# A change to a kernel

A Trainium2 kernel in raw Bass. Each change is traced through the code before it is run; then its result is given, and at the end why.

## The inputs

From the reference program:

~~~python
kernel_name = 'mk_gnn_preln_d4_gnn_r8_20fe96'
~~~

The reference program's inputs, by name, type and shape:

~~~text
x: float32 [6250, 128]
src: int32 [106250]
dst: int32 [106250]
L0_gnn_mlp_w1: float32 [256, 64]
L0_gnn_mlp_b1: float32 [64]
L0_gnn_mlp_w2: float32 [64, 1]
L0_gnn_mlp_b2: float32 [1]
L0_gnn_conv_w: float32 [128, 128]
L0_gnn_conv_b: float32 [128]
L1_gnn_W1: float32 [128, 256]
L1_gnn_b1: float32 [256]
L1_gnn_W2: float32 [256, 128]
L1_gnn_b2: float32 [128]
L2_gnn_Wm1: float32 [128, 256]
L2_gnn_bm1: float32 [256]
L2_gnn_Wm2: float32 [256, 128]
L2_gnn_bm2: float32 [128]
L2_gnn_Wn1: float32 [256, 256]
L2_gnn_bn1: float32 [256]
L2_gnn_Wn2: float32 [256, 128]
L2_gnn_bn2: float32 [128]
L3_gnn_W0: float32 [128, 128]
L3_gnn_b0: float32 [128]
L3_gnn_W1: float32 [128, 128]
L3_gnn_b1: float32 [128]
L3_gnn_W2: float32 [128, 128]
L3_gnn_b2: float32 [128]
~~~

## The kernel

This version passes the check below. Parts that the changes do not touch are left out, as marked.

~~~python
import concourse.bass as bass
from concourse import mybir
from contextlib import ExitStack
P = 128
N = 6250
E = 106250
D = 128
MH = 64
HID = 256
EPS = 1e-5
WIN_SHIFT = 7
NW = -(-N // P)
CB = 5
NC = -(-NW // CB)
NB = NC * CB
CN = CB * P
T = -(-E // P)
TC = -(-T // P)
TPAD = TC * P
STEPS = T + NW - 1
S = 4
RING = 6
# ... lines 23 to 25 left out
KEYS = 4
NORMS = 4
GROUPS = -(-STEPS // S)
# ... lines 29 to 34 stand in the diff
EARLIER = len(SETS) - 1
# ... lines 36 to 38 left out
RUN = 1024
RUN_TILES = RUN // P
RUNS = -(-E // RUN)
SLOTS = RUNS - 1
RA = RUNS // S
COLS = RUNS * RUN_TILES
# ... lines 45 to 56 left out
def after(eng, sem, value):
    if value > 0:
        eng.wait_ge(sem, value)
def pipeline(count, stages):
    for at in range(count + max(lag for lag, _ in stages)):
        for lag, stage in stages:
            if 0 <= at - lag < count:
                stage(at - lag)
class Own:
    def __init__(self, eng, sem):
        self.eng, self.sem, self.n = eng, sem, 0
    def done(self, instruction):
        instruction.then_inc(self.sem, 1)
        self.n += 1
    def wait(self):
        self.eng.wait_ge(self.sem, self.n)
def build(nc, a, out):
    f32, i32, bf16, f16 = mybir.dt.float32, mybir.dt.int32, mybir.dt.bfloat16, mybir.dt.float16
    ALU, ACT, AX = mybir.AluOpType, mybir.ActivationFunctionType, mybir.AxisListType
    ENG = mybir.EngineType
    table = nc.dram_tensor("table", (NB * P, MH + D), f32, kind="Internal").ap()
    h_rows = nc.dram_tensor("h_rows", (GROUPS, P, S * D), f32, kind="Internal").ap()
    low_list = nc.dram_tensor("low_list", (KPAD, P), bf16, kind="Internal").ap()
    edge_list = [nc.dram_tensor(n, (TPAD, P), i32, kind="Internal").ap() for n in ("src_list", "dst_list")]
    key_list = nc.dram_tensor("key_list", (KPAD, P), f32, kind="Internal").ap()
    adj = nc.dram_tensor("adj", (BLOCKS * P << ROW_BITS, 1), f16, kind="Internal").ap()
    adj_rows = adj.rearrange("(w p r) o -> w p (r o)", p=P, r=1 << ROW_BITS)
    with ExitStack() as ctx, ExitStack() as early:
        def sb(name, shape, dt=f32, at=ctx):
            return at.enter_context(nc.sbuf_tensor(name, shape, dt))
        def sem(name):
            return ctx.enter_context(nc.semaphore(name))
        x = sb("x", [P, NB, D])
        acc = sb("acc", [P, NB, D])
# ... lines 91 to 97 left out
        ident = sb("ident", [P, P])
# ... lines 99 to 102 left out
        room = spare_sum[:, :, :].rearrange("p c j -> p (c j)").bitcast(f32)
# ... lines 104 to 111 stand in the diff
        w_up2 = sb("w_L2_gnn_Wn1", [P, 2, HID])
        w_down = {n: sb("w_" + n, [P, 2, D]) for n in ("L1_gnn_W2", "L2_gnn_Wm2", "L2_gnn_Wn2")}
        b_row = {n: sb("b_" + n, [P, D]) for n in ("L0_gnn_conv_b", "L1_gnn_b2", "L2_gnn_bm2", "L2_gnn_bn2",
                                                   "L3_gnn_b0", "L3_gnn_b1", "L3_gnn_b2")}
        b_col = {n: sb("b_" + n, [P, 2]) for n in ("L1_gnn_b1", "L2_gnn_bm1", "L2_gnn_bn1")}
        b_mlp1 = sb("b_mlp1", [P, MH])
        w_mlp2 = sb("w_mlp2", [P, MH])
        b_mlp2 = sb("b_mlp2", [P, 1])
        half_b2 = sb("half_b2", [P, 1])
        src_of = sb("src_of", [P, KPAD], i32, early)
        local_dst = sb("local_dst", [P, KPAD], f32, early)
        window_of = sb("window_of", [P, KPAD], i32, early)
        weight = sb("weight", [P, KPAD], f32, early)
        tile_of = sb("tile_of", [P, TC], i32, early)
        h = sb("h", [P, NB, D], f32, early)
        dst_mlp = sb("dst_mlp", [P, NB, PARTS, MH], bf16, early)
        key = sb("key", [P, KPAD], f32, early)
        key_row = sb("key_row", [P, KEYS, S, P], f32, early)
        chunk_of = sb("chunk_of", [P, KPAD], f32, early)
# ... lines 131 to 145 left out
        ones = sb("ones", [P, P], f32, early)
# ... lines 147 to 153 left out
        rest = sb("rest", [P, 2, S], f32, early)
        weight_parts = sb("weight_parts", [P, 2, S, PARTS + 1], bf16, early)
        logit = sb("logit", [P, 2, S], f32, early)
        tanh_half = sb("tanh_half", [P, 2, S], f32, early)
# ... lines 158 to 176 stand in the diff
            onehot = sb("onehot", [P, SUMS, S, P], f32, turned)
# ... lines 178 to 201 left out
        stats_d = sb("stats_d", [P, nc.vector.BN_STATS_DIM])
# ... lines 203 to 212 stand in the diff
        ps_onehot_t = ps[:, 0:2 * BANK].bitcast(bf16).rearrange("p (r n) -> p r n", r=2)[:, :, 0:S * P].rearrange(
            "p r (s e) -> p r s e", s=S)
        ps_mlp = ps[:, 4 * BANK:6 * BANK].rearrange("p (r s m) -> p r s m", r=2, m=MH)
# ... lines 216 to 232 stand in the diff
        ps_down = ps[:, 5 * BANK:5 * BANK + D]
        def signals(name):
            return dict(
                fed=sem(name + "_fed"),
                turned=sem(name + "_turned"),
                turned_sb=sem(name + "_turned_sb"),
                multiplied=sem(name + "_multiplied"),
                taken=sem(name + "_taken"),
                written=sem(name + "_written"),
                stored=sem(name + "_stored"),
                variances=sem(name + "_variances"),
                roots=sem(name + "_roots"),
# ... lines 245 to 251 stand in the diff
        UPDATE = dict(kind="update", up=w_up2, up_b=b_col["L2_gnn_bn1"], down=w_down["L2_gnn_Wn2"])
# ... lines 253 to 255 left out
        LAYER = [GCN1, MESSAGE, UPDATE, GCN3A, GCN3B, GCN3C]
# ... lines 257 to 259 left out
        iotas = sem("iotas")
        prep = sem("prep")
        reached_set = sem("reached_set")
        tiles_counted = sem("tiles_counted")
        tile_of_set = sem("tile_of_set")
        steps_in = sem("steps_in")
        rows_f_set = sem("rows_f_set")
# ... lines 267 to 274 stand in the diff
        passed = sem("passed")
# ... lines 276 to 282 left out
        rows_n_set = sem("rows_n_set")
# ... lines 284 to 335 left out
        d_root = sem("d_root")
# ... lines 337 to 344 stand in the diff
            return range(SCATTERS * g // GROUPS, SCATTERS * (g + 1) // GROUPS)
# ... lines 346 to 366 left out
        def _(sp):
# ... lines 368 to 374 stand in the diff
            sp.wait_ge(pads_set, 2)
            for e, name in enumerate(("src", "dst")):
                sp.dma_start(rows_i[0:rest_rows, e, TC - 1, :],
# ... lines 378 to 397 stand in the diff
            sp.wait_ge(zero_set, 1)
            for g in range(GROUPS):
                rows_gathered(sp, g)
                sp.dma_start(h_rows[g].rearrange("p (s d) -> p s d", s=S), rows_0[:, g % RING, :, MH:MH + D]).then_inc(rows_kept[g % RING], 16)
# ... lines 402 to 439 left out
            for b in range(DB - 5, DB):
# ... lines 441 to 447 stand in the diff
        @block.gpsimd
        def _(pool):
            nc.gpsimd.iota(step_iota[:, :], [[1, KPAD]], base=0, channel_multiplier=0,
                           allow_small_or_imprecise_dtypes=True).then_inc(iotas, 1)
            nc.gpsimd.iota(tile_iota[:, :], [[P, TC]], base=0, channel_multiplier=1,
                           allow_small_or_imprecise_dtypes=True).then_inc(iotas, 1)
# ... lines 454 to 469 left out
            nc.gpsimd.affine_select(out=shift[:, :], in_=shift[:, :], compare_op=ALU.not_equal, fill=-1.0, base=1,
                                    pattern=[[-1, P]], channel_multiplier=1).then_inc(iotas, 1)
            nc.gpsimd.iota(dump[:, :], [[1, S]], base=DUMP * P, channel_multiplier=1 << ROW_BITS).then_inc(iotas, 1)
            nc.gpsimd.iota(dump_f[:, :], [[1, S]], base=DUMP * P, channel_multiplier=1 << ROW_BITS,
                           allow_small_or_imprecise_dtypes=True).then_inc(iotas, 1)
            nc.gpsimd.iota(spare_row[:, :, :], [[1, SLOTS], [0, RUN_TILES]], base=SPARE * P, channel_multiplier=0,
# ... lines 476 to 487 stand in the diff
                after(pool, rows_kept[g % RING], 16 * (g // RING))
                for s in range(S):
                    k = g * S + s
                    nc.gpsimd.indirect_dma_start(out=rows_0[:, g % RING, s, :], out_offset=None, in_=table[:, :],
                                                 in_offset=bass.IndirectOffsetOnAxis(ap=src_of[:, k:k + 1], axis=0)).then_inc(gathered[g % RING], 16)
            def scatter(g):
                pool.wait_ge(deduped, g + 1)
                for s in range(S):
                    k = g * S + s
# ... lines 497 to 503 stand in the diff
            for g in range(SCATTERS):
# ... lines 505 to 535 stand in the diff
                nc.scalar.copy(onehot_t[:, g % 2], ps_onehot_t[:, g % 2]).then_inc(e_turned_sb, 1)
# ... lines 537 to 540 left out
            def tanh_group(g):
                act.wait_ge(e_logit, g + 1)
                after(act, e_weight, g - 1)
# ... lines 544 to 550 stand in the diff
            nc.scalar.activation(dinv[:, :, :], dinv[:, :, :], ACT.Sqrt).then_inc(degree_roots, 1)
# ... lines 552 to 601 left out
                    take_root()
# ... lines 603 to 622 stand in the diff
            last.then_inc(nat_turned, 1)
# ... lines 624 to 645 stand in the diff
                    after(pe, p["turned_sb"], i)
                    for b in range(CB):
                        last = nc.tensor.transpose(ps_t[:, b * P:(b + 1) * P], chunk[:, b, :], ident[:, :])
                    last.then_inc(p["turned"], 1)
                def multiply(i):
                    after(pe, p["turned_sb"], i + 1)
                    after(pe, p["taken"], i)
                    for b in range(CB):
                        last = nc.tensor.matmul(ps_out[:, b, :], chunk_t[:, b * P:(b + 1) * P], p["conv"][:, :],
                                                start=True, stop=True)
                    last.then_inc(p["multiplied"], 1)
                pipeline(NC, [(0, turn), (1, multiply)])
# ... lines 658 to 690 left out
            def sum_rows(g):
                pe.wait_ge(onehots, GROUPS + g + 1)
                after(pe, added, (g - SUMS + 1) * S)
                pe.wait_ge(rows_back[g % RING], 16 * (g // RING + 1))
                for s in range(S):
                    last = nc.tensor.matmul(products[:, g % SUMS, s, :], onehot[:, g % SUMS, s, :], rows[:, g % RING, s, :],
# ... lines 697 to 705 stand in the diff
            pipeline(GROUPS, [(4, sum_degrees), (1, dst_half), (0, turn_onehots)])
# ... lines 707 to 769 left out
                    last = nc.tensor.matmul(ps_down, source_t[:, 0, :], one["conv"][:, :], start=True, stop=True)
# ... lines 771 to 797 left out
        def _(dve):
            made = [0]
            def link(instruction):
                made[0] += 1
                instruction.then_inc(prep, 1)
                dve.wait_ge(prep, made[0])
# ... lines 804 to 818 stand in the diff
                last = nc.vector.tensor_scalar(reached[:, c, :], step_iota[:, :], last_step[:, c:c + 1], None, ALU.is_gt)
            last.then_inc(reached_set, 1)
            for n in range(EARLIER):
# ... lines 822 to 837 stand in the diff
            dve.wait_ge(nat_changes, 1)
            nc.vector.tensor_scalar(changed[:, :].rearrange("p (h k) -> p h k", h=2), ps_changes, 0.0, None,
                                    ALU.not_equal).then_inc(changed_set, 1)
            of_runs = dst_nat[:, RUN_TILES:COLS].rearrange("p (n t) -> p n t", t=RUN_TILES)
# ... lines 842 to 851 stand in the diff
            nc.vector.tensor_copy(src_i[:, :], src_nat[:, :])
# ... lines 853 to 867 left out
            for k in range(2):
                at = COLS - 1 - (1 - k) * S
# ... lines 870 to 872 left out
            link(nc.vector.scalar_tensor_tensor(src_nat[:, :].rearrange("p (h k) -> p h k", h=2), ps_runs, float(1 << ROW_BITS),
                                                src_nat[:, :].rearrange("p (h k) -> p h k", h=2), ALU.mult, ALU.add))
# ... lines 875 to 893 stand in the diff
                return dinv[:, n, bass.ds(i * CB, CB)].unsqueeze(2).to_broadcast([P, CB, D])
            def row(b, m=D):
                return b[:, :].unsqueeze(1).to_broadcast([P, CB, m])
            def normalize(p, i, own, into):
                dve.sem_inc(passed, 1)
                for b in range(CB):
                    last = nc.vector.bn_stats(stats[:, b, :], x[:, bass.ds(i * CB + b, 1), :].rearrange("p o d -> p (o d)"))
                own.done(last)
                own.wait()
                dve.sem_inc(passed, 1)
                for b in range(CB):
                    last = nc.vector.bn_aggr(moments[:, b, :], stats[:, b, :])
                own.done(last)
                own.wait()
                nc.vector.tensor_scalar(rstd[:, :], moments[:, :, 1], EPS, None, ALU.add).then_inc(p["variances"], 1)
                after(dve, p["roots"], i + 1)
                own.done(nc.vector.reciprocal(rstd[:, :], rstd[:, :]))
                own.wait()
                for b in range(CB):
                    last = nc.vector.tensor_scalar(into[:, b, :], x[:, bass.ds(i * CB + b, 1), :].rearrange("p o d -> p (o d)"),
                                                   moments[:, b, 0:1], rstd[:, b:b + 1], ALU.subtract, ALU.mult)
                own.done(last)
                own.wait()
            def chunks(p, pre_item, post_item):
                own_pre, own_post = Own(dve, p["own_pre"]), Own(dve, p["own_post"])
                def pre_stage(i):
                    pre_item(i, own_pre)
                def post_stage(i):
                    after(dve, p["multiplied"], i + 1)
                    post_item(i, own_post)
                pipeline(NC, [(0, pre_stage), (1, post_stage)])
# ... lines 925 to 949 stand in the diff
# ... lines 950 to 983 left out
            def write_weights(g):
# ... lines 985 to 992 left out
                nc.vector.tensor_tensor(left, now, split[:, :, 0], ALU.subtract).then_inc(splitting, 1)
                dve.wait_ge(splitting, g * 4 + 3)
# ... lines 995 to 1001 stand in the diff
            for part in range(1, PARTS):
                nc.vector.tensor_tensor(deg[:, :, 0], deg[:, :, 0], deg[:, :, part], ALU.add).then_inc(inverses, 1)
                dve.wait_ge(inverses, part)
            both = deg[:, :, 0:PARTS + 1:PARTS].rearrange("p b c -> p c b")
            nc.vector.tensor_scalar(deg_ok[:, :, :], both, 1.0, 0.0, ALU.add, ALU.is_gt)
            nc.vector.tensor_scalar(dinv[:, :, :], both, 1.0, 1e-30, ALU.add, ALU.max).then_inc(inverses, 1)
# ... lines 1008 to 1055 left out
                nc.vector.tensor_tensor(chunk[:, :, :], some(acc, i), inverse(0, i), ALU.mult).then_inc(CONV0["fed"], 1)
# ... lines 1057 to 1071 left out
                nc.vector.tensor_tensor(to[2], table_f[:, :, :], to[1], ALU.subtract).then_inc(CONV0["written"], 1)
# ... lines 1073 to 1186 left out
~~~

## The check

Each version is built for the chip and then run in the instruction-level simulator with its race detector on. The run must end, and the outputs must be finite and agree with the reference within bounds. A version can fail by a data race, a semaphore race, a deadlock, NaN or inf, wrong values, a read of memory that it has not written, or a refusal by the build. The simulator fills memory that was never written with NaN and refuses most reads of bytes that still belong to an earlier tile.

## Change 1, to the kernel above

~~~diff
--- before.py
+++ after.py
@@ -29,6 +29,10 @@
 KPAD = TPAD
 FAR = 1 << 20
 PARTS = 3
+MB = 4
+MC = -(-NW // MB)
+STAT = ((0, 24), (24, NW))
+X_PIECES = ((0, 12), (12, 24), (24, 36), (36, N // P))
 assert KPAD >= GROUPS * S and 1 << WIN_SHIFT == P
 DB = -(-N // P)
 SETS = ((0, 28), (28, 38), (38, 44), (44, 47), (47, DB))
@@ -104,8 +108,23 @@
         chunk = room[:, 0:CN].rearrange("p (b d) -> p b d", b=CB)
         chunk_t = room[:, CN:2 * CN]
         table_f = room[:, 2 * CN:3 * CN].rearrange("p (b d) -> p b d", b=CB)
-        dst_rest, src_mlp = (room[:, 2 * CN + k * CB * MH:2 * CN + (k + 1) * CB * MH].rearrange("p (b m) -> p b m", b=CB)
-                             for k in range(2))
+        node_pre = room[:, 0:2 * MB * D].rearrange("p (r b d) -> p r b d", r=2, b=MB)
+        node_t = room[:, 2 * MB * D:4 * MB * D].rearrange("p (r n) -> p r n", r=2)
+        at = 4 * MB * D
+        dst_rest = room[:, at:at + MB * MH].rearrange("p (b m) -> p b m", b=MB)
+        at += MB * MH
+        node_stats = room[:, at:at + NW * nc.vector.BN_STATS_DIM].rearrange("p (b c) -> p b c", b=NW)
+        at += NW * nc.vector.BN_STATS_DIM
+        node_moments = room[:, at:at + NW * nc.vector.BN_AGGR_DIM].rearrange("p (b c) -> p b c", b=NW)
+        at += NW * nc.vector.BN_AGGR_DIM
+        node_rstd = room[:, at:at + NW]
+        at += NW
+        shift = room[:, at:at + P]
+        at += P
+        upto = room[:, at:at + P // 2].bitcast(bf16)
+        at += P // 2
+        ones_b = room[:, at:at + P // 2].bitcast(bf16)
+        assert at + P // 2 <= DB * P // 2
         w_mlp_cat = sb("w_mlp_cat", [P, 2 * MH])
         w_conv = {n: sb("w_" + n, [P, D]) for n in ("L0_gnn_conv_w", "L3_gnn_W0", "L3_gnn_W1", "L3_gnn_W2")}
         w_up = {n: sb("w_" + n, [P, HID]) for n in ("L1_gnn_W1", "L2_gnn_Wm1")}
@@ -158,19 +177,14 @@
         with ExitStack() as first:
             step_iota = sb("step_iota", [P, KPAD], f32, first)
             window_f = sb("window_f", [P, KPAD], f32, first)
-            shift = sb("shift", [P, P], f32, first)
-            upto = sb("upto", [P, P], bf16, first)
-            rows_n = sb("rows_n", [P, 2, TC, P], f32, first)
+            under_rows = sb("under_rows", [P, RING * S * (MH + D) - 2 * KPAD], f32, first)
+            carried = sb("carried", [P, SLOTS * RUN_TILES], f32, first)
+            spare_row = sb("spare_row", [P, SLOTS, RUN_TILES], f32, first)
+            place_n = sb("place_n", [P, KPAD], i32, first)
+            changed = sb("changed", [P, KPAD], bf16, first)
+            late = sb("late", [P, SLOTS], f32, first)
             src_nat = sb("src_nat", [P, KPAD], f32, first)
-            dst_nat = sb("dst_nat", [P, KPAD], f32, first)
-            changed = sb("changed", [P, KPAD], bf16, first)
-            carried = sb("carried", [P, SLOTS * RUN_TILES], f32, first)
-            late = sb("late", [P, EARLIER, SLOTS], f32, first)
-            spare_row = sb("spare_row", [P, SLOTS, RUN_TILES], f32, first)
-        place_n = step_iota.ap().bitcast(i32)
-        src_i, dst_i = (rows_n[:, e, :, :].rearrange("p c j -> p (c j)").bitcast(i32) for e in range(2))
-        low_i = src_i.rearrange("p (c j) -> p c j", c=TC)
-        low_b = rows_n[:, 1, :, :].rearrange("p c j -> p (c j)").bitcast(bf16)[:, 0:TC * P].rearrange("p (c j) -> p c j", c=TC)
+        dst_nat = weight
         key_rows = src_nat[:, :].rearrange("p (c j) -> p c j", c=TC)
         with ExitStack() as turned:
             rows = sb("rows", [P, RING, S, D], f32, turned)
@@ -203,10 +217,18 @@
         moments_d = sb("moments_d", [P, nc.vector.BN_AGGR_DIM])
         rstd_d = sb("rstd_d", [P, 1])
         zero16 = slot_of[:, :, :].rearrange("p w j -> p (w j)").bitcast(f16)
-        rows_i = h.ap().rearrange("p b d -> p (b d)").bitcast(i32)[:, 0:2 * TC * P].rearrange(
-            "p (e c j) -> p e c j", e=2, c=TC)
-        reached = acc.ap().rearrange("p b d -> p (b d)")[:, 0:TC * KPAD].rearrange("p (c k) -> p c k", c=TC)
-        rows_f = acc.ap().rearrange("p b d -> p (b d)")[:, 0:2 * TC * P].rearrange("p (e c j) -> p e c j", e=2, c=TC)
+        rows_i = key_row.ap().rearrange("p r s e -> p (r s e)").bitcast(i32)[:, 0:2 * TC * P].rearrange("p (e c j) -> p e c j", e=2, c=TC)
+        spot = acc.ap().rearrange("p b d -> p (b d)")
+        REACHED = TC * KPAD // 2
+        reached = spot[:, 0:REACHED].bitcast(bf16).rearrange("p (c k) -> p c k", c=TC)
+        rows_f = spot[:, 0:2 * TC * P].rearrange("p (e c j) -> p e c j", e=2, c=TC)
+        rows_s = rows_f.bitcast(i32)
+        low_i = spot[:, 2 * TC * P:3 * TC * P].bitcast(i32).rearrange("p (c j) -> p c j", c=TC)
+        low_b = spot[:, 3 * TC * P:3 * TC * P + TC * P // 2].bitcast(bf16).rearrange("p (c j) -> p c j", c=TC)
+        rows_n = rows_f
+        src_i, dst_i = (rows_n[:, e, :, :].rearrange("p c j -> p (c j)").bitcast(i32) for e in range(2))
+        src_mlp = spot[:, REACHED:REACHED + NW * MH].rearrange("p (b m) -> p b m", b=NW)
+        assert 3 * TC * P + TC * P // 2 <= REACHED and REACHED + NW * MH <= NB * D
         ps = ctx.enter_context(nc.psum_tensor("ps", [P, 4096], f32))
         BANK = 512
         products = ps[:, 0:SUMS * BANK].rearrange("p (r s d) -> p r s d", r=SUMS, s=S)
@@ -216,17 +238,19 @@
         ps_deg = ps[:, 6 * BANK:6 * BANK + NW * (PARTS + 1)]
         ps_inv = ps[:, 4 * BANK:8 * BANK].rearrange("p (r h n) -> p r h n", r=2, h=2)[:, :, :, 0:S // 2 * PARTS * DB].rearrange(
             "p r h (s t c) -> p r h s t c", s=S // 2, t=PARTS)
+        ps_node_t = ps[:, 0:2 * BANK].rearrange("p (r n) -> p r n", r=2)
+        ps_node = ps[:, 2 * BANK:4 * BANK].rearrange("p (r b d) -> p r b d", r=2, b=MB)
         ps_t = ps[:, 0:CN]
         ps_out = ps[:, 2 * BANK:2 * BANK + CN].rearrange("p (b d) -> p b d", b=CB)
-        ps_tile_halves = ps[:, 0:2 * BANK].rearrange("p (h k) -> p h k", h=2)[:, :, 0:KPAD // 2]
-        ps_tile_t = ps[:, 2 * BANK:2 * BANK + TC]
-        ps_edges = ps[:, 3 * BANK:3 * BANK + 2 * TC * P].rearrange("p (e k) -> p e k", e=2)
-        ps_changes = ps[:, 3 * BANK:5 * BANK].rearrange("p (h k) -> p h k", h=2)[:, :, 0:KPAD // 2]
-        ps_runs = ps[:, 5 * BANK:7 * BANK].rearrange("p (h k) -> p h k", h=2)[:, :, 0:KPAD // 2]
-        ps_keys = ps[:, 3 * BANK:3 * BANK + KPAD]
-        ps_carry_b = ps[:, 7 * BANK:7 * BANK + SLOTS]
-        ps_needed = ps[:, 7 * BANK + P + 1:7 * BANK + P + 1 + EARLIER]
-        ps_carry_p = ps[:, 7 * BANK + P:7 * BANK + P + 1]
+        ps_tile_halves = ps[:, 4 * BANK:6 * BANK].rearrange("p (h k) -> p h k", h=2)[:, :, 0:KPAD // 2]
+        ps_tile_t = ps[:, 6 * BANK:6 * BANK + TC]
+        ps_needed = ps[:, 7 * BANK:7 * BANK + EARLIER]
+        ps_edges = ps[:, 4 * BANK:4 * BANK + 2 * TC * P].rearrange("p (e k) -> p e k", e=2)
+        ps_changes = ps[:, 4 * BANK:6 * BANK].rearrange("p (h k) -> p h k", h=2)[:, :, 0:KPAD // 2]
+        ps_runs = ps_changes
+        ps_keys = ps[:, 4 * BANK:4 * BANK + KPAD]
+        ps_carry_b = ps[:, 6 * BANK:6 * BANK + SLOTS]
+        ps_carry_p = ps[:, 7 * BANK:7 * BANK + 1]
         ps_sum = [ps[:, k * BANK:k * BANK + PARTS * D] for k in range(3)]
         ps_turn = ps[:, 3 * BANK:3 * BANK + 2 * D].rearrange("p (n d) -> p n d", n=2)
         ps_up = ps[:, 4 * BANK:4 * BANK + 2 * D].rearrange("p (h d) -> p h d", h=2)
@@ -245,7 +269,6 @@
                 own_pre=sem(name + "_own_pre"),
                 own_post=sem(name + "_own_post"),
             )
-        MLP = dict(signals("mlp"), turned_as="relu", conv=w_mlp_cat)
         CONV0 = dict(signals("conv0"), conv=w_conv["L0_gnn_conv_w"])
         GCN1 = dict(kind="gcn1", up=w_up["L1_gnn_W1"], up_b=b_col["L1_gnn_b1"], down=w_down["L1_gnn_W2"])
         MESSAGE = dict(kind="message", up=w_up["L2_gnn_Wm1"], up_b=b_col["L2_gnn_bm1"], down=w_down["L2_gnn_Wm2"])
@@ -267,8 +290,22 @@
         edges_turned = sem("edges_turned")
         steps_set = sem("steps_set")
         x_pad_set = sem("x_pad_set")
-        x_in = sem("x_in")
+        x_in = [sem(f"x_in{k}") for k in range(len(X_PIECES))]
+        node_weights_in = sem("node_weights_in")
         weights_in = sem("weights_in")
+        variances = sem("variances")
+        roots_set = sem("roots_set")
+        node_own = sem("node_own")
+        node_fed = sem("node_fed")
+        h_set = sem("h_set")
+        node_turned = sem("node_turned")
+        node_turned_sb = sem("node_turned_sb")
+        node_multiplied = sem("node_multiplied")
+        first_parts = sem("first_parts")
+        node_taken = sem("node_taken")
+        src_mlp_set = sem("src_mlp_set")
+        node_left = sem("node_left")
+        node_table_stored = sem("node_table_stored")
         low_set = sem("low_set")
         low_stored = sem("low_stored")
         inverses_split = sem("inverses_split")
@@ -337,8 +374,12 @@
         d_own = sem("d_own")
         out_set = sem("out_set")
         out_stored = sem("out_stored")
-        LOADS = 2 + len(w_conv) + len(w_up) + len(w_down) + 1 + len(b_row) + 2 * len(b_col) + 3
+        NODE_LOADS = 5
+        LOADS = len(w_conv) + len(w_up) + len(w_down) + 1 + len(b_row) + 2 * len(b_col)
+        STEPS_READ = 8
         block = ctx.enter_context(nc.Block())
+        def node_blocks(i):
+            return i * MB, min((i + 1) * MB, NW)
         def rows_gathered(eng, g):
             eng.wait_ge(gathered[g % RING], 16 * S * (g // RING + 1))
         def counted(g):
@@ -368,7 +409,6 @@
             full = (TC - 1) * P
             rest_rows = E // P - full
             whole = N // P
-            sp.dma_start(x[:, 0:whole, :], a["x"][0:whole * P, :].rearrange("(b p) d -> p b d", p=P)).then_inc(x_in, 16)
             for e, name in enumerate(("src", "dst")):
                 sp.dma_start(rows_i[:, e, 0:TC - 1, :],
                              a[name][0:full * P].rearrange("(c p j) -> p c j", p=P, j=P)).then_inc(rows_in, 16)
@@ -378,20 +418,25 @@
                              a[name][full * P:(full + rest_rows) * P].rearrange("(p j) -> p j", j=P)).then_inc(rows_in, 16)
                 sp.dma_start(rows_i[rest_rows:rest_rows + 1, e, TC - 1, 0:E % P],
                              a[name][(full + rest_rows) * P:E].rearrange("(p j) -> p j", p=1)).then_inc(rows_in, 16)
+            for k, (b0, b1) in enumerate(X_PIECES):
+                sp.dma_start(x[:, b0:b1, :], a["x"][b0 * P:b1 * P, :].rearrange("(b p) d -> p b d", p=P)).then_inc(x_in[k], 16)
             sp.wait_ge(x_pad_set, 1)
-            sp.dma_start(x[0:N % P, whole, :], a["x"][whole * P:N, :]).then_inc(x_in, 16)
+            sp.dma_start(x[0:N % P, whole, :], a["x"][whole * P:N, :]).then_inc(x_in[-1], 16)
             sp.wait_ge(rows_in, 16 * 6)
             for e in range(2):
                 sp.dma_start(edge_list[e].rearrange("(c p) j -> p c j", p=P), rows_i[:, e, :, :]).then_inc(lists_stored, 16)
+            for i in range(MC):
+                b0, b1 = node_blocks(i)
+                to = table[b0 * P:b1 * P, :].rearrange("(b p) d -> p b d", p=P)
+                sp.wait_ge(h_set, i + 1)
+                sp.dma_start(to[:, :, MH:MH + D], h[:, b0:b1, :]).then_inc(node_table_stored, 16)
+                sp.wait_ge(src_mlp_set, i + 1)
+                sp.dma_start(to[:, :, 0:MH], src_mlp[:, b0:b1, :]).then_inc(node_table_stored, 16)
+                if i == STEPS_READ:
+                    sp.wait_ge(low_set, 1)
+                    sp.dma_start(low_list.rearrange("(c p) j -> p c j", p=P), low_b[:, :, :]).then_inc(low_stored, 16)
             sp.wait_ge(key_rows_set, 1)
             sp.dma_start(key_list.rearrange("(c p) j -> p c j", p=P), key_rows[:, :, :]).then_inc(keys_stored, 16)
-            sp.wait_ge(low_set, 1)
-            sp.dma_start(low_list.rearrange("(c p) j -> p c j", p=P), low_b[:, :, :]).then_inc(low_stored, 16)
-            for i in range(NC):
-                to = table[i * CN:(i + 1) * CN, :].rearrange("(b p) d -> p b d", p=P)
-                sp.wait_ge(MLP["written"], i + 1)
-                sp.dma_start(to[:, :, 0:MH], src_mlp[:, :, :]).then_inc(MLP["stored"], 16)
-                sp.dma_start(to[:, :, MH:MH + D], h[:, i * CB:(i + 1) * CB, :]).then_inc(MLP["stored"], 16)
             sp.wait_ge(keys_stored, 16)
             for n in range(counted(2).stop):
                 load_keys(sp, n)
@@ -441,7 +486,7 @@
                 sp.wait_ge(out_set, b + 1)
                 rows_here = min(P, N - b * P)
                 sp.dma_start(out[b * P:b * P + rows_here, :], x[0:rows_here, b, :]).then_inc(out_stored, 16)
-            sp.wait_ge(MLP["stored"], 32 * NC)
+            sp.wait_ge(node_table_stored, 32 * MC)
             sp.wait_ge(low_stored, 16)
             sp.wait_ge(lists_stored, 32)
             sp.wait_ge(out_stored, 16 * DB)
@@ -476,12 +521,13 @@
                            allow_small_or_imprecise_dtypes=True).then_inc(iotas, 1)
             nc.gpsimd.iota(chunk_iota[:, :, :], [[0, PARTS], [1, DB]], base=0, channel_multiplier=0,
                            allow_small_or_imprecise_dtypes=True).then_inc(iotas, 1)
+            nc.gpsimd.memset(ones_b, 1.0).then_inc(iotas, 1)
             nc.gpsimd.memset(zero16, 0.0).then_inc(zero_set, 1)
             pool.wait_ge(tile_of_set, 1)
             pool.wait_ge(lists_stored, 32)
             for e in range(2):
                 for c in range(TC):
-                    nc.gpsimd.indirect_dma_start(out=rows_i[:, e, c, :], out_offset=None, in_=edge_list[e][:, :],
+                    nc.gpsimd.indirect_dma_start(out=rows_s[:, e, c, :], out_offset=None, in_=edge_list[e][:, :],
                                                  in_offset=bass.IndirectOffsetOnAxis(ap=tile_of[:, c:c + 1], axis=0)).then_inc(steps_in, 16)
             def gather(g):
                 after(pool, e_pre, g - RING + 1)
@@ -497,7 +543,8 @@
                     after(pool, scattered[s], 16 * g)
                     nc.gpsimd.indirect_dma_start(out=adj[:, :], out_offset=bass.IndirectOffsetOnAxis(ap=place[:, k:k + 1], axis=0),
                                                  in_=count16[:, k:k + 1], in_offset=None, compute_op=ALU.add).then_inc(scattered[s], 16)
-            pool.wait_ge(MLP["stored"], 32 * NC)
+            pool.wait_ge(steps_set, 1)
+            pool.wait_ge(node_table_stored, 32 * MC)
             for g in range(GROUPS):
                 gather(g)
             pool.wait_ge(zeroed, 16 * (BLOCKS + 1))
@@ -505,31 +552,44 @@
                 scatter(g)
         @block.scalar
         def _(act):
-            loads = [(w_mlp_cat[:, 0:MH], a["L0_gnn_mlp_w1"][0:D, :]), (w_mlp_cat[:, MH:2 * MH], a["L0_gnn_mlp_w1"][D:2 * D, :])]
-            loads += [(w[:, :], a[n][:, :]) for n, w in list(w_conv.items()) + list(w_up.items())]
+            node_loads = [(w_mlp_cat[:, 0:MH], a["L0_gnn_mlp_w1"][0:D, :]), (w_mlp_cat[:, MH:2 * MH], a["L0_gnn_mlp_w1"][D:2 * D, :]),
+                          (b_mlp1[:, :], a["L0_gnn_mlp_b1"].partition_broadcast(P)),
+                          (w_mlp2[:, :], a["L0_gnn_mlp_w2"].rearrange("m o -> (m o)").partition_broadcast(P)),
+                          (b_mlp2[:, :], a["L0_gnn_mlp_b2"].partition_broadcast(P))]
+            for where, what in node_loads:
+                act.dma_start(where, what).then_inc(node_weights_in, 16)
+            loads = [(w[:, :], a[n][:, :]) for n, w in list(w_conv.items()) + list(w_up.items())]
             loads += [(w[:, :, :], a[n].rearrange("(h p) d -> p h d", p=P)) for n, w in list(w_down.items()) + [("L2_gnn_Wn1", w_up2)]]
             loads += [(b[:, :], a[n].partition_broadcast(P)) for n, b in b_row.items()]
             loads += [(b[:, k:k + 1], a[n][k * P:(k + 1) * P].rearrange("(p o) -> p o", o=1)) for n, b in b_col.items() for k in range(2)]
-            loads += [(b_mlp1[:, :], a["L0_gnn_mlp_b1"].partition_broadcast(P)),
-                      (w_mlp2[:, :], a["L0_gnn_mlp_w2"].rearrange("m o -> (m o)").partition_broadcast(P)),
-                      (b_mlp2[:, :], a["L0_gnn_mlp_b2"].partition_broadcast(P))]
             for where, what in loads:
                 act.dma_start(where, what).then_inc(weights_in, 16)
+            for n, (b0, b1) in enumerate(STAT):
+                act.wait_ge(variances, n + 1)
+                nc.scalar.activation(node_rstd[:, b0:b1], node_rstd[:, b0:b1], ACT.Sqrt).then_inc(roots_set, 1)
+            def relu_nodes(i):
+                b0, b1 = node_blocks(i)
+                act.wait_ge(node_fed, i + 1)
+                nc.scalar.activation(h[:, b0:b1, :], node_pre[:, i % 2, 0:b1 - b0, :], ACT.Relu).then_inc(h_set, 1)
+            def copy_nodes(i):
+                b0, b1 = node_blocks(i)
+                act.wait_ge(node_turned, i + 1)
+                after(act, node_multiplied, i - 1)
+                nc.scalar.activation(node_t[:, i % 2, 0:(b1 - b0) * P], ps_node_t[:, i % 2, 0:(b1 - b0) * P], ACT.Relu).then_inc(node_turned_sb, 1)
+            def take_first_part(i):
+                b0, b1 = node_blocks(i)
+                act.wait_ge(node_multiplied, i + 1)
+                nc.scalar.copy(dst_mlp[:, b0:b1, 0, :], ps_node[:, i % 2, 0:b1 - b0, MH:2 * MH]).then_inc(first_parts, 1)
+            pipeline(MC, [(0, relu_nodes), (0, copy_nodes), (1, take_first_part)])
             def dense(p):
                 def copy_turned(i):
                     after(act, p["turned"], i + 1)
                     after(act, p["multiplied"], i)
-                    if p.get("turned_as") == "relu":
-                        nc.scalar.activation(chunk_t[:, :], ps_t, ACT.Relu).then_inc(p["turned_sb"], 1)
-                    else:
-                        nc.scalar.copy(chunk_t[:, :], ps_t).then_inc(p["turned_sb"], 1)
+                    nc.scalar.copy(chunk_t[:, :], ps_t).then_inc(p["turned_sb"], 1)
                 def take_roots(i):
                     after(act, p["variances"], i + 1)
                     nc.scalar.activation(rstd[:, :], rstd[:, :], ACT.Sqrt).then_inc(p["roots"], 1)
-                if p is MLP:
-                    pipeline(NC, [(0, take_roots), (0, copy_turned)])
-                else:
-                    pipeline(NC, [(0, copy_turned), (1, take_roots)])
+                pipeline(NC, [(0, copy_turned), (1, take_roots)])
             def copy_onehot(g):
                 act.wait_ge(e_turned, g + 1)
                 after(act, e_dst, g - 1)
@@ -544,7 +604,6 @@
                 nc.scalar.activation(tanh_half[:, g % 2], logit[:, g % 2], ACT.Tanh, bias=half_b2[:, 0:1],
                                      scale=0.5).then_inc(e_tanh, 1)
             act.wait_ge(weights_in, 16 * LOADS)
-            dense(MLP)
             act.wait_ge(steps_set, 1)
             pipeline(GROUPS, [(1, copy_onehot), (3, tanh_group), (2, gelu_group)])
             act.wait_ge(inverses, PARTS)
@@ -603,20 +662,45 @@
             behind(LAYERS - 1, DB - 1)
         @block.tensor
         def _(pe):
-            pe.wait_ge(iotas, 15)
+            pe.wait_ge(iotas, 16)
             pe.wait_ge(reached_set, 1)
             for k0 in range(0, KPAD, KPAD // 2):
                 for c in range(TC):
-                    nc.tensor.matmul(ps_tile_halves[:, k0 // (KPAD // 2), :], ones[:, :], reached[:, c, k0:k0 + KPAD // 2],
+                    nc.tensor.matmul(ps_tile_halves[:, k0 // (KPAD // 2), :], ones_b, reached[:, c, k0:k0 + KPAD // 2],
                                      start=(c == 0), stop=(c == TC - 1))
             for k in range(TC):
                 for c in range(TC):
-                    last = nc.tensor.matmul(ps_tile_t[:, k:k + 1], reached[:, c, k * P:(k + 1) * P], ones[:, 0:1],
+                    last = nc.tensor.matmul(ps_tile_t[:, k:k + 1], reached[:, c, k * P:(k + 1) * P], ones_b[:, 0:1],
                                             start=(c == 0), stop=(c == TC - 1))
             last.then_inc(tiles_counted, 1)
             pe.wait_ge(in_sets_set, 1)
             nc.tensor.matmul(ps_needed, ones[:, :], in_sets_p[:, :], start=True, stop=True).then_inc(needed_counted, 1)
+            def turn_nodes(i):
+                b0, b1 = node_blocks(i)
+                pe.wait_ge(node_fed, i + 1)
+                after(pe, node_turned_sb, i - 1)
+                for b in range(b1 - b0):
+                    last = nc.tensor.transpose(ps_node_t[:, i % 2, b * P:(b + 1) * P], node_pre[:, i % 2, b, :], ident[:, :])
+                last.then_inc(node_turned, 1)
+            def multiply_nodes(i):
+                b0, b1 = node_blocks(i)
+                pe.wait_ge(node_turned_sb, i + 1)
+                after(pe, node_taken, i - 1)
+                after(pe, first_parts, i - 1)
+                for b in range(b1 - b0):
+                    last = nc.tensor.matmul(ps_node[:, i % 2, b, :], node_t[:, i % 2, b * P:(b + 1) * P], w_mlp_cat[:, :], start=True, stop=True)
+                last.then_inc(node_multiplied, 1)
+            def turn_steps(i):
+                if i == STEPS_READ:
+                    pe.wait_ge(rows_f_set, 1)
+                    for e in range(2):
+                        for c in range(TC):
+                            last = nc.tensor.transpose(ps_edges[:, e, c * P:(c + 1) * P], rows_f[:, e, c, :], ident[:, :])
+                    last.then_inc(edges_turned, 1)
+            pe.wait_ge(node_weights_in, 16 * NODE_LOADS)
+            pipeline(MC, [(0, turn_nodes), (1, multiply_nodes), (1, turn_steps)])
             pe.wait_ge(rows_n_set, 1)
+            pe.wait_ge(steps_set, 1)
             for e in range(2):
                 for c in range(TC):
                     last = nc.tensor.transpose(ps_edges[:, e, c * P:(c + 1) * P], rows_n[:, e, c, :], ident[:, :])
@@ -624,22 +708,17 @@
             pe.wait_ge(nat_set, 1)
             ends = dst_nat[:, RUN_TILES - 1:RUN_TILES - 1 + RUN_TILES * SLOTS:RUN_TILES]
             for k in range(2):
-                nc.tensor.matmul(ps_changes[:, k, :], shift[:, :], dst_nat[:, k * (KPAD // 2):(k + 1) * (KPAD // 2)], start=True, stop=True)
+                nc.tensor.matmul(ps_changes[:, k, :], shift, dst_nat[:, k * (KPAD // 2):(k + 1) * (KPAD // 2)], start=True, stop=True)
             nc.tensor.matmul(ps_carry_b, ident[:, P - 1:P].to_broadcast([P, P]), ends, start=True, stop=True)
             nc.tensor.matmul(ps_carry_p[0:SLOTS, :], ends, ident[:, P - 1:P], start=True, stop=True).then_inc(nat_changes, 1)
             pe.wait_ge(changed_set, 1)
             for k in range(2):
-                last = nc.tensor.matmul(ps_runs[:, k, :], upto[:, :], changed[:, k * (KPAD // 2):(k + 1) * (KPAD // 2)], start=True, stop=True)
+                last = nc.tensor.matmul(ps_runs[:, k, :], upto, changed[:, k * (KPAD // 2):(k + 1) * (KPAD // 2)], start=True, stop=True)
             last.then_inc(runs_counted, 1)
             pe.wait_ge(keys_set, 1)
             for c in range(TC):
                 last = nc.tensor.transpose(ps_keys[:, c * P:(c + 1) * P], key[:, c * P:(c + 1) * P], ident[:, :])
             last.then_inc(keys_turned, 1)
-            pe.wait_ge(rows_f_set, 1)
-            for e in range(2):
-                for c in range(TC):
-                    last = nc.tensor.transpose(ps_edges[:, e, c * P:(c + 1) * P], rows_f[:, e, c, :], ident[:, :])
-            last.then_inc(edges_turned, 1)
             def dense(p):
                 def turn(i):
                     after(pe, p["fed"], i + 1)
@@ -697,9 +776,6 @@
                                             start=True, stop=True)
                 last.then_inc(summed, 1)
             pe.wait_ge(weights_in, 16 * LOADS)
-            pe.wait_ge(steps_set, 1)
-            dense(MLP)
-            pe.wait_ge(MLP["taken"], NC)
             pe.wait_ge(zero_set, 1)
             add_no_degrees(True)
             pe.wait_ge(degrees_set, 1)
@@ -804,15 +880,15 @@
             nc.vector.memset(rows_i[:, 0, TC - 1, :], 0).then_inc(pads_set, 1)
             nc.vector.memset(rows_i[:, 1, TC - 1, :], FAR).then_inc(pads_set, 1)
             nc.vector.memset(x[:, N // P:NB, :], 0.0).then_inc(x_pad_set, 1)
+            nc.vector.memset(h[:, NW:NB, :], 0.0)
             nc.vector.memset(deg[:, :, :], 0.0)
             nc.vector.memset(key[:, COLS:KPAD], 0.0)
             nc.vector.memset(place[:, COLS:KPAD], 0)
             link(nc.vector.memset(weight_parts[:, :, :, :], 1.0))
             dve.wait_ge(rows_in, 16 * 6)
-            nc.vector.tensor_copy(rows_n[:, :, :, :], rows_i[:, :, :, :]).then_inc(rows_n_set, 1)
             link(nc.vector.tensor_scalar(last_window_i[:, :], rows_i[:, 1, :, P - 1], WIN_SHIFT, None, ALU.arith_shift_right))
             link(nc.vector.tensor_copy(last_window[:, :], last_window_i[:, :]))
-            dve.wait_ge(iotas, 15)
+            dve.wait_ge(iotas, 16)
             link(nc.vector.scalar_tensor_tensor(last_step[:, :], last_window[:, :], float(NW - 1), tile_iota[:, :],
                                                 ALU.min, ALU.add))
             for c in range(TC):
@@ -822,16 +898,79 @@
                 last = nc.vector.tensor_scalar(in_sets[:, n, :], last_window[:, :], float(SETS[n][1]), None, ALU.is_lt)
             link(last)
             nc.vector.tensor_reduce(in_sets_p[:, :], in_sets[:, :, :], AX.X, ALU.add).then_inc(in_sets_set, 1)
+            def node_stats_of(n):
+                for b in range(*STAT[n]):
+                    last = nc.vector.bn_stats(node_stats[:, b, :], x[:, b, :])
+                link(last)
+                for b in range(*STAT[n]):
+                    last = nc.vector.bn_aggr(node_moments[:, b, :], node_stats[:, b, :])
+                link(last)
+                b0, b1 = STAT[n]
+                nc.vector.tensor_scalar(node_rstd[:, b0:b1], node_moments[:, b0:b1, 1], EPS, None, ALU.add).then_inc(variances, 1)
+            def invert_roots(n):
+                b0, b1 = STAT[n]
+                dve.wait_ge(roots_set, n + 1)
+                link(nc.vector.reciprocal(node_rstd[:, b0:b1], node_rstd[:, b0:b1]))
+            for k in range(2):
+                dve.wait_ge(x_in[k], 16)
+            node_stats_of(0)
+            dve.wait_ge(tiles_counted, 1)
+            nc.vector.tensor_copy(tile_of[:, :], ps_tile_t).then_inc(tile_of_set, 1)
+            dve.wait_ge(x_in[2], 16)
+            dve.wait_ge(x_in[3], 32)
+            node_stats_of(1)
+            invert_roots(0)
+            link(nc.vector.tensor_tensor(window_f[:, :].rearrange("p (h k) -> p h k", h=2),
+                                         step_iota[:, :].rearrange("p (h k) -> p h k", h=2), ps_tile_halves, ALU.subtract))
+            nc.vector.tensor_copy(window_of[:, :], window_f[:, :])
             dve.wait_ge(needed_counted, 1)
             link(nc.vector.tensor_copy(needed[:, :], ps_needed))
             link(nc.vector.tensor_scalar(needed[:, :], needed[:, :], BATCH_SHIFT, None, ALU.arith_shift_right))
             link(nc.vector.tensor_scalar(needed[:, :], needed[:, :], float(16 * RUN_TILES), float(16 * RUN_TILES), ALU.mult, ALU.add))
             nc.vector.tensor_scalar(needed[:, :], needed[:, :], 16 * SCATTERS, None, ALU.min).then_inc(needed_set, 1)
-            dve.wait_ge(tiles_counted, 1)
-            nc.vector.tensor_copy(tile_of[:, :], ps_tile_t).then_inc(tile_of_set, 1)
-            link(nc.vector.tensor_tensor(window_f[:, :].rearrange("p (h k) -> p h k", h=2),
-                                         step_iota[:, :].rearrange("p (h k) -> p h k", h=2), ps_tile_halves, ALU.subtract))
-            nc.vector.tensor_copy(window_of[:, :], window_f[:, :])
+            invert_roots(1)
+            left = [0]
+            def leave(instruction):
+                left[0] += 1
+                instruction.then_inc(node_left, 1)
+                dve.wait_ge(node_left, left[0])
+            def norm_nodes(i):
+                b0, b1 = node_blocks(i)
+                after(dve, node_turned, i - 1)
+                after(dve, h_set, i - 1)
+                for b in range(b0, b1):
+                    last = nc.vector.tensor_scalar(node_pre[:, i % 2, b - b0, :], x[:, b, :], node_moments[:, b, 0:1], node_rstd[:, b:b + 1],
+                                                   ALU.subtract, ALU.mult)
+                last.then_inc(node_fed, 1)
+            def split_nodes(i):
+                b0, b1 = node_blocks(i)
+                rest = dst_rest[:, 0:b1 - b0, :]
+                dve.wait_ge(node_multiplied, i + 1)
+                nc.vector.tensor_tensor(src_mlp[:, b0:b1, :], ps_node[:, i % 2, 0:b1 - b0, 0:MH],
+                                        b_mlp1[:, :].unsqueeze(1).to_broadcast([P, b1 - b0, MH]), ALU.add).then_inc(src_mlp_set, 1)
+                dve.wait_ge(first_parts, i + 1)
+                nc.vector.tensor_tensor(rest, ps_node[:, i % 2, 0:b1 - b0, MH:2 * MH], dst_mlp[:, b0:b1, 0, :], ALU.subtract).then_inc(node_taken, 1)
+                dve.wait_ge(node_taken, i + 1)
+                leave(nc.vector.tensor_copy(dst_mlp[:, b0:b1, 1, :], rest))
+                leave(nc.vector.tensor_tensor(dst_mlp[:, b0:b1, 2, :], rest, dst_mlp[:, b0:b1, 1, :], ALU.subtract))
+            def read_steps(i):
+                if i == STEPS_READ:
+                    dve.wait_ge(steps_in, 16 * 2 * TC)
+                    link(nc.vector.tensor_scalar(low_i[:, :, :], rows_s[:, 0, :, :], P - 1, None, ALU.bitwise_and))
+                    nc.vector.tensor_copy(low_b[:, :, :], low_i[:, :, :]).then_inc(low_set, 1)
+                    nc.vector.tensor_copy(rows_f, rows_s).then_inc(rows_f_set, 1)
+            def take_steps(i):
+                if i == STEPS_READ:
+                    dve.wait_ge(edges_turned, 1)
+                    link(nc.vector.tensor_copy(src_of[:, :], ps_edges[:, 0, :]))
+                    nc.vector.scalar_tensor_tensor(local_dst[:, :], window_f[:, :], -float(P), ps_edges[:, 1, :],
+                                                   ALU.mult, ALU.add).then_inc(steps_set, 1)
+            dve.wait_ge(node_weights_in, 16 * NODE_LOADS)
+            pipeline(MC, [(0, norm_nodes), (0, read_steps), (2, split_nodes), (3, take_steps)])
+            nc.vector.tensor_copy(rows_n, rows_i).then_inc(rows_n_set, 1)
+            link(nc.vector.tensor_scalar(place_n[:, :], src_of[:, :], WIN_SHIFT, None, ALU.arith_shift_right))
+            nc.vector.tensor_copy(chunk_of[:, :], place_n[:, :])
+            link(nc.vector.tensor_scalar(half_b2[:, :], b_mlp2[:, :], 0.5, None, ALU.mult))
             dve.wait_ge(nat_turned, 1)
             nc.vector.tensor_copy(src_nat[:, :], ps_edges[:, 0, :])
             nc.vector.tensor_copy(dst_nat[:, :], ps_edges[:, 1, :]).then_inc(nat_set, 1)
@@ -842,10 +981,11 @@
             in_runs = carried[:, :].rearrange("p (n t) -> p n t", t=RUN_TILES)
             nc.vector.tensor_copy(carry_p[0:SLOTS, :], ps_carry_p[0:SLOTS, :])
             nc.vector.tensor_tensor(in_runs, of_runs, ps_carry_b.unsqueeze(2).to_broadcast([P, SLOTS, RUN_TILES]), ALU.is_equal)
-            for n in range(EARLIER):
-                link(nc.vector.tensor_scalar(late[:, n, :], ps_carry_b, float(P * SETS[n][1]), float(P), ALU.is_ge, ALU.mult))
-                link(nc.vector.tensor_tensor(spare_row[:, :, :], spare_row[:, :, :],
-                                             late[:, n, :].unsqueeze(2).to_broadcast([P, SLOTS, RUN_TILES]), ALU.add))
+            link(nc.vector.tensor_scalar(late[:, :], ps_carry_b, float(P * SETS[0][1]), None, ALU.is_ge))
+            for n in range(1, EARLIER):
+                link(nc.vector.scalar_tensor_tensor(late[:, :], ps_carry_b, float(P * SETS[n][1]), late[:, :], ALU.is_ge, ALU.add))
+            link(nc.vector.scalar_tensor_tensor(spare_row[:, :, :], late[:, :].unsqueeze(2).to_broadcast([P, SLOTS, RUN_TILES]), float(P),
+                                                spare_row[:, :, :], ALU.mult, ALU.add))
             link(nc.vector.tensor_tensor(spare_row[:, :, :], spare_row[:, :, :], of_runs, ALU.subtract))
             link(nc.vector.tensor_tensor(spare_row[:, :, :], spare_row[:, :, :], in_runs, ALU.mult))
             link(nc.vector.tensor_tensor(of_runs, of_runs, spare_row[:, :, :], ALU.add))
@@ -875,19 +1015,6 @@
             nc.vector.tensor_copy(by_group(key), by_tile(src_nat)).then_inc(keys_set, 1)
             dve.wait_ge(keys_turned, 1)
             nc.vector.tensor_copy(key_rows[:, :, :].rearrange("p c j -> p (c j)"), ps_keys).then_inc(key_rows_set, 1)
-            dve.wait_ge(steps_in, 16 * 2 * TC)
-            nc.vector.tensor_copy(rows_f, rows_i[:, :, :, :]).then_inc(rows_f_set, 1)
-            link(nc.vector.tensor_scalar(low_i[:, :, :], rows_i[:, 0, :, :], P - 1, None, ALU.bitwise_and))
-            nc.vector.tensor_copy(low_b[:, :, :], low_i[:, :, :]).then_inc(low_set, 1)
-            dve.wait_ge(edges_turned, 1)
-            link(nc.vector.tensor_copy(src_of[:, :], ps_edges[:, 0, :]))
-            nc.vector.scalar_tensor_tensor(local_dst[:, :], window_f[:, :], -float(P), ps_edges[:, 1, :],
-                                           ALU.mult, ALU.add).then_inc(steps_set, 1)
-            link(nc.vector.tensor_scalar(place_n[:, :], src_of[:, :], WIN_SHIFT, None, ALU.arith_shift_right))
-            nc.vector.tensor_copy(chunk_of[:, :], place_n[:, :])
-            dve.wait_ge(weights_in, 16 * LOADS)
-            link(nc.vector.tensor_scalar(half_b2[:, :], b_mlp2[:, :], 0.5, None, ALU.mult))
-            dve.wait_ge(x_in, 32)
             def some(t, i):
                 return t[:, bass.ds(i * CB, CB), :]
             def inverse(n, i):
@@ -925,25 +1052,6 @@
             def take(p, i, instruction):
                 instruction.then_inc(p["taken"], 1)
                 after(dve, p["taken"], i + 1)
-            def mlp_pre(i, own):
-                after(dve, MLP["turned"], i)
-                normalize(MLP, i, own, chunk)
-                nc.vector.tensor_scalar(some(h, i), chunk[:, :, :], 0.0, None, ALU.max).then_inc(MLP["fed"], 1)
-            def mlp_post(i, own):
-                after(dve, MLP["stored"], i * 32)
-                nc.vector.tensor_tensor(src_mlp[:, :, :], ps_out[:, :, 0:MH], row(b_mlp1, MH), ALU.add).then_inc(MLP["written"], 1)
-                own.done(nc.vector.tensor_copy(dst_rest[:, :, :], ps_out[:, :, MH:2 * MH]))
-                own.wait()
-                for part in range(PARTS):
-                    to = dst_mlp[:, bass.ds(i * CB, CB), part, :]
-                    if part < PARTS - 1:
-                        own.done(nc.vector.tensor_copy(to, dst_rest[:, :, :]))
-                        own.wait()
-                        own.done(nc.vector.tensor_tensor(dst_rest[:, :, :], dst_rest[:, :, :], to, ALU.subtract))
-                        own.wait()
-                    else:
-                        nc.vector.tensor_copy(to, dst_rest[:, :, :]).then_inc(MLP["taken"], 1)
-            chunks(MLP, mlp_pre, mlp_post)
             def dedupe(n):
                 j = n % 2
                 dve.wait_ge(key_row_in[n % KEYS], 16 * (n // KEYS + 1))
@@ -995,7 +1103,6 @@
                 nc.vector.tensor_copy(split[:, :, 1], left).then_inc(splitting, 1)
                 dve.wait_ge(splitting, g * 4 + 4)
                 nc.vector.tensor_tensor(split[:, :, 2], left, split[:, :, 1], ALU.subtract).then_inc(e_weight, 1)
-            dve.wait_ge(steps_set, 1)
             pipeline(GROUPS, [(4, write_weights), (3, reduce_logits), (2, add_halves), (0, write_onehots)])
             dve.wait_ge(degrees_set, 2)
             link(nc.vector.tensor_copy(deg[:, 0:NW, :], ps_deg.rearrange("p (w c) -> p w c", w=NW)))
~~~

### Trace

1. Hunks in order.
   - Constants MB=4, MC=13, STAT, X_PIECES.
   - `room` is recarved for node buffers, `shift`, `upto`, `ones_b`.
   - The `first` stack is recut, with `place_n` its own tile and `dst_nat = weight`.
   - `rows_i` moves to `key_row`. `reached`, `rows_f`, `low_*` and `src_mlp` lie in `acc`.
   - PSUM: node banks 0-3, prep banks 4-7.
   - MLP semaphores are replaced by node ones, and the load counts change.
   - SP gets x pieces and a table store per four blocks. Pool gets `ones_b`, gathers into `rows_s`, and a `steps_set` wait.
   - ACT, PE and DVE get a 13-trip node pipeline with the step read at trip 8.
   - DVE gets a new `late` sum. Several waits are dropped.

2. Does the carving fit? NW=49, TC=7, KPAD=896. With statistics of 6 and moments of 2 per block, `room` runs 2048, 2304, 2598, 2696, 2745, 2873, 2937, 3001, against 49*64=3136. `acc`: REACHED=3136, `low_b` ends at 2688+448=3136, and `src_mlp` ends at 6272 of 6400. `key_row` has 2048 floats for the 1792 of `rows_i`. The asserts hold. `first` grows by about 2 KiB, but its sibling stacks are left out, so no total can be formed.

3. Are the counts right? Node loads: 2+1+1+1=5. The others: 4+2+3+1+7+6=23, which is LOADS. Table stores: 13 trips of two give 32*13. `x_in[3]` receives piece 3 and the tail, hence 32. `iotas` gains one increment from the `ones_b` memset, and both printed waits move to 16.

4. `reached` is overwritten by the gathers into `rows_s`. Can they come early? Pool waits `tile_of_set`, which DVE raises after `tiles_counted`, the last PE read. Values 0 and 1 are exact in bf16, and both matmul operands are bf16. `low_i` is linked before `low_b`, and only afterwards does `tensor_copy(rows_f, rows_s)` convert in place over exactly the same addresses. The reuse as `rows_n` follows `edges_turned`, so PE has finished reading.

5. `rows_i` under `key_row`: could `load_keys` overwrite it while the list store reads? SP reaches `load_keys` after `keys_stored`, hence after DVE passed `steps_in`, and Pool issued those gathers only after `lists_stored` 32. DVE's `rows_n` copy also precedes `key_rows_set`. The chain closes.

6. PSUM banks in prep. `ps_tile_halves` uses 4-5, `ps_tile_t` 6, `ps_needed` 7. The `ps_needed` matmul may run beside DVE's read of bank 6, a different bank. `ps_edges` spans 2048..3840. Its 128-column pieces start at multiples of 128, so none crosses a bank. PE writes it after `rows_f_set`, which follows the linked DVE reads of banks 4-7. The second use waits `steps_set`. `ps_runs` reuses `ps_changes` after `changed_set`, and `ps_keys` comes after `keys_set`. `ps_carry_b` is alone in bank 6 meanwhile. `ps_deg` overwrites bank 6 after `keys_turned`, later than DVE's carry reads.

7. Node trips. Trip 0: norm writes slot 0; `node_fed` 1; PE turns into bank 0; ACT writes `h` and `node_t`; PE multiplies into bank 2; ACT copies part 0; DVE splits. Trip 2 reuses slot 0: norm waits `node_turned` 1 and `h_set` 1; turn waits `node_turned_sb` 1; copy waits `node_multiplied` 1; multiply waits `node_taken` 1 and `first_parts` 1. Each names trip 0's reader. Trip 12 has b0=48, b1=49, one block, and all slices agree.

8. Can trip 8 deadlock? DVE at 8 waits `steps_in`, which needs only Pool and the earlier SP list store. PE at 9 runs `multiply_nodes(8)` before waiting `rows_f_set`, which DVE raised at 8. DVE at 10 needs `node_multiplied` 9, already issued; at 11 it needs `node_turned` 10, from PE's turn(9), ahead of `turn_steps(8)`. SP's `low_set` wait follows `src_mlp_set` 9 and is met. No cycle.

9. In `split_nodes`, DVE reads `ps_node[..., 0:MH]` after `node_multiplied`, while ACT reads `[..., MH:2*MH]` after the same value. Are they ordered? The `first_parts` wait comes only before DVE's second read. So bank 2 or 3 is read by both engines, all quadrants, at disjoint columns. The Trainium skill's PSUM page says such read-read pairs can collide on silicon. Both are reads, so there is no ordinary data race and neither value depends on order. Whether the simulator's detector counts read pairs is not shown. This is the main risk.

10. Dropped waits. DVE lost `steps_set`, but its `nat_turned` wait follows PE's own `steps_set` wait, so `local_dst` is complete. DVE lost `weights_in`; `half_b2` is covered by `node_weights_in`, and PE and ACT still wait `weights_in` before the edge phase.

11. Block 49: `dst_mlp` and table block 49 are no longer written. Are they read? Windows are step minus tile count. At step 879 the count is 831 and the window 48; `ALU.min` with NW-1 caps the rest. `h` block 49 gets a memset. No unwritten read is visible.

12. Early gathers: they start after `steps_set`. `step_iota`, `window_f` and `under_rows` total 1792+2816=4608, the size of RING*S*(MH+D). So `place_n`, `src_nat` and `carried` lie beyond it, and the last printed read of `window_f` feeds `steps_set`. The declaration of `rows_0` is left out, as are the tiles that may overlie `src_nat` while `key_rows` is being stored.

13. `late`: a sum of four 0/1 tests, times P, added to `spare_row`, equals the old loop. `scalar_tensor_tensor` has one PSUM tensor input, which is legal. `dst_nat` in `weight` is used before the first printed weight writes.

14. Weighing: semaphore counts, lifetimes and the pipeline close. The riskiest new access is the paired ACT and DVE read of `ps_node`; its data hazards are closed by `after(pe, node_taken, i - 1)` and `after(pe, first_parts, i - 1)`, leaving only a read-read bank overlap. Next is the unseen placement over `src_nat`. A pass is the likelier forecast, with a race verdict as the main alternative.

Verdict before the run: it passes the check (chance of passing: 60 in 100).

### Result

The version failed with a data race.

~~~text
PsumBankConflict: PSUM bank conflict (core 0): Activation READ(ps) and the earlier DVE READ(ps) both use PSUM bank 2, partitions 0-31, and nothing orders them: the earlier instruction is DVE instruction #145 and engine Activation is only synchronized with DVE instructions through #140.
Prior Instruction I-71223 : DVE TensorTensor wait:S[node_multiplied]>=1 out=[dt.float32@acc_set+3136:[[6400, 128], [1, 256]]] in=[dt.float32@ps_set+1024:[[4096, 128], [128, 4], [1, 64]], dt.float32@b_mlp1_set:[[64, 128], [0, 4], [1, 64]]] op=AluOpType.add  update:S[src_mlp_set]++1
Current Instruction I-9991 : ACT TensorCopy wait:S[node_multiplied]>=1 out=[dt.bfloat16@dst_mlp_set:[[9600, 128], [192, 4], [1, 64]]] in=[dt.float32@ps_set+1088:[[4096, 128], [128, 4], [1, 64]]]  update:S[first_parts]++1
~~~

## Trying a fix

Step 9 found it. DVE's `src_mlp` add at `ps_set+1024` and Activation's `first_parts` copy at `ps_set+1088` both read bank 2 after `node_multiplied` 1. DVE must wait `first_parts` before either of its reads; that wait stands one instruction too late.

~~~diff
--- before.py
+++ after.py
@@ -947,7 +947,7 @@
                 rest = dst_rest[:, 0:b1 - b0, :]
                 dve.wait_ge(node_multiplied, i + 1)
+                dve.wait_ge(first_parts, i + 1)
                 nc.vector.tensor_tensor(src_mlp[:, b0:b1, :], ps_node[:, i % 2, 0:b1 - b0, 0:MH],
                                         b_mlp1[:, :].unsqueeze(1).to_broadcast([P, b1 - b0, MH]), ALU.add).then_inc(src_mlp_set, 1)
-                dve.wait_ge(first_parts, i + 1)
                 nc.vector.tensor_tensor(rest, ps_node[:, i % 2, 0:b1 - b0, MH:2 * MH], dst_mlp[:, b0:b1, 0, :], ALU.subtract).then_inc(node_taken, 1)
                 dve.wait_ge(node_taken, i + 1)
~~~

Activation's read now completes before either DVE read of that bank. Two trips later PE waits `node_taken` before rewriting it, so Activation's next read there follows DVE's. The moved wait adds no cycle, because `split_nodes` already waited for it without signalling PE or Activation's copy in between. No count or space changes. The remaining risk is a second fault in left-out lines, likely around the tiles placed over `src_nat` or the early gathers. Chance of passing: 71 in 100.

The patched version passed the check.

The run confirms that waiting `first_parts` before both DVE reads closes the conflict; the patched version was not run on a chip. It cures the fault. Given up is the overlap of DVE's bias add with Activation's copy of the same slot, so `src_mlp_set`, and with it SP's second store of the trip, now follows that copy. The kept `node_multiplied` wait is implied by `first_parts`.

## Why change 1 failed

The rule comes from the Trainium skill's PSUM page: two engines may not use one bank and quadrant at once, reads against reads included, even at disjoint columns. Before the change DVE alone read `ps_out` in the MLP phase, while ACT read `ps_t` in other banks. A chip would be harmed if the reads overlap in time: the page measured ScalarE and VectorE reads colliding with an error status and wrong data.

The trace in hindsight. Step 9 found the exact pair and called it "the main risk". It also said "Both are reads, so there is no ordinary data race" and "Whether the simulator's detector counts read pairs is not shown", and step 14 forecast a pass. The result files this PSUM bank conflict as a data race. That "neither value depends on order" holds only while the two reads do not overlap: the page says colliding readers mostly get wrong data.

Step 14 was right that `after(pe, node_taken, i - 1)` and `after(pe, first_parts, i - 1)` close the data hazards of slot reuse, and it named the read-read bank overlap they leave. Those waits hold PE back from reusing a slot; they do nothing between ACT and DVE within one trip. Its error was to treat that overlap as minor enough to forecast a pass. The patched version passes with the order of those two readers as its one repair.

Step 13 calls the `late` update legal with one PSUM tensor input, which stands. Step 3's 23 loads and step 2's offsets recount correctly.

To carry over. When a change lets two of TensorE, ScalarE and VectorE access one PSUM bank and quadrant, look for a semaphore, or a chain of them, that orders the two accesses, even when both only read and their columns are disjoint.
